# A change to a kernel

A Trainium2 kernel in raw Bass. Each change is traced through the code before it is run; then its result is given, and at the end why.

## The inputs

From the reference program:

~~~python
kernel_name = 'mk_macaron_d2_jaxref_r8_85de09'
~~~

The reference program's inputs, by name, type and shape:

~~~text
L0_attn_in_features: float32 [4, 512, 128]
L0_attn_q_proj_weight: float32 [128, 128]
L0_attn_k_proj_weight: float32 [128, 128]
L0_attn_v_proj_weight: float32 [128, 128]
L0_attn_o_proj_weight: float32 [128, 128]
L0_ffn_gate_w: float32 [16, 128]
L0_ffn_gate_bias: float32 [16]
L0_ffn_Wg: float32 [16, 64, 128]
L0_ffn_Wu: float32 [16, 64, 128]
L0_ffn_Wd: float32 [16, 128, 64]
L0_ffn_Ws_g: float32 [128, 128]
L0_ffn_Ws_u: float32 [128, 128]
L0_ffn_Ws_d: float32 [128, 128]
L1_attn_Wa: float32 [128, 128]
L1_attn_Wx: float32 [128, 128]
L1_attn_ba: float32 [128]
L1_attn_bx: float32 [128]
L1_attn_Lam: float32 [128]
L1_ffn_wg: float32 [128, 8]
L1_ffn_w1: float32 [8, 128, 512]
L1_ffn_b1: float32 [8, 512]
L1_ffn_w2: float32 [8, 512, 128]
L1_ffn_b2: float32 [8, 128]
~~~

## The kernel

This version passes the check below. Parts that the changes do not touch are left out, as marked.

~~~python
from contextlib import ExitStack
import concourse.bass as bass
from concourse import mybir
F32 = mybir.dt.float32
F32R = mybir.dt.float32r
BF16 = mybir.dt.bfloat16
U32 = mybir.dt.uint32
ALU = mybir.AluOpType
ACT = mybir.ActivationFunctionType
X = mybir.AxisListType.X
XY = mybir.AxisListType.XY
P = 128
B, S = 4, 512
TB = S // P
NT = B * TB
E0, I0, G0, TOPG, TOPK = 16, 64, 4, 2, 4
NH, DH = 16, 8
HG = NH // 4
E1, H1 = 8, 512
CAP = B * S // E1
HC = H1 // P
R_TOK, R_GATE, R_MEAN, R_RSTD, ROW = P, P + 1, P + 2, P + 3, P + 4
EPS = 1e-5
BIG = 1e30
C_ID, C_TRI, C_MASK, C_ME, C_MG, C_NI8, C_E256, C_CQ, C_CK, C_KB, C_TOK = 0, 128, 256, 384, 896, 928, 936, 944, 945, 946, 947
C_N = 963
W_UNIT = (0, 1024, 2048)
W_GATE = 2304
W_N = 2320
Q_OFF, K_OFF, V_OFF, O_OFF, A_OFF, X_OFF, G_OFF, PJ_N = 0, 512, 1024, 1152, 1280, 1408, 1536, 1544
V_LAM, V_BA, V_BX, V_B1 = 0, 1, 2, 3
ST_F0, ST_AT, ST_F1, ST_M0, ST_RG, ST_M1 = range(6)
Q_UNITS = ([(0, 0, 4, P)] + [(1, h, 2, 2 * P) for h in (0, 2)] + [(2, h, 1, 3 * P) for h in range(4)] +
           [(3, h, 1, 4 * P) for h in range(4)])
K_UNITS = ([(0, h, 1, 4 * P) for h in range(4)] + [(1, h, 1, 3 * P) for h in range(4)] +
           [(2, h, 2, 2 * P) for h in (0, 2)] + [(3, 0, 4, P)])
UN = len(K_UNITS)
K_LAST = [max(n for n, u in enumerate(K_UNITS) if u[0] == k) for k in range(TB)]
def build(nc, x_in, wup, wdn, proj, w1, w2, vecs, bias0, b2, consts, out):
    ctx = ExitStack()
    with ctx:
        def sb(name, shape, dt=F32):
            return ctx.enter_context(nc.sbuf_tensor(name, shape, dt))
        def sem(name):
            return ctx.enter_context(nc.semaphore(name))
        xs = sb("xs", [P, NT, ROW])
        xn = sb("xn", [P, NT, P])
        stats = sb("stats", [P, 2, TB, 6])
        veps = sb("veps", [P, 2, TB])
        mhalf = sb("mhalf", [P, TB])
        xh = [sb(f"xh{i}", [P, S], F32R) for i in range(3)]
        xl = [sb(f"xl{i}", [P, S], F32R) for i in range(3)]
        cst = sb("cst", [P, C_N])
        identb = sb("identb", [P, P], BF16)
        maskb = sb("maskb", [P, P], BF16)
        trib = sb("trib", [P, P], BF16)
        onesb = sb("onesb", [P, P], BF16)
        meb = sb("meb", [P, 512], BF16)
        mgb = sb("mgb", [P, 32], BF16)
        arena_f = sb("arena_f", [P, 8192])
        arena_r = sb("arena_r", [P, 8192], F32R)
        stage = arena_f[:, 0:4096]
        wuh = sb("wuh", [P, W_N], F32R)
        wul = sb("wul", [P, W_N], F32R)
        wds = sb("wds", [P, 9, P])
        pjh = sb("pjh", [P, PJ_N], F32R)
        pjl = sb("pjl", [P, PJ_N], F32R)
        w1h, w1l = arena_r[:, 0:4096], arena_r[:, 4096:8192]
        w2s = arena_f[:, 4096:8192].rearrange("p (c m) -> p c m", m=P)
        vec = sb("vec", [P, V_B1 + E1 * HC])
        b0s = sb("b0s", [P, E0])
        b2s = sb("b2s", [P, E1, P])
        sp_t = sb("sp_t", [P, 8])
        sil = sb("sil", [P, 2, 512])
        act = sb("act", [P, 3, 512])
        actT = sb("actT", [P, 2, 512])
        sig = sb("sig", [P, TB * E0])
        sfc = sb("sfc", [P, TB * E0])
        msk = sb("msk", [P, TB * E0])
        gt4 = sb("gt4", [P, 6, TB * G0 * 2])
        cmpg = sb("cmpg", [P, TB, G0, 2, G0], BF16)
        cmpe = sb("cmpe", [P, TB, E0, 2, E0], BF16)
        rank = sb("rank", [P, TB * E0])
        tsum = sb("tsum", [P, 3, TB])
        cw = sb("cw", [P, 2, TB, E0])
        qraw = [sb(f"qraw{i}", [P, S], F32R) for i in range(2)]
        qaug = [sb(f"qaug{i}", [P, S], F32R) for i in range(2)]
        qkh = sb("qkh", [P, S], F32R)
        krow = [sb(f"krow{i}", [P, S], F32R) for i in range(2)]
        kz = [arena_r[:, 2048 * i:2048 * i + 2048].rearrange("p (h s) -> p h s", h=4) for i in range(3)]
        va = [arena_f[:, 4096 + 2048 * i:6144 + 2048 * i].rearrange("p (t h c) -> p t h c", h=NH, c=32)
              for i in range(2)]
        mpad = [sb(f"mpad{i}", [P, TB, P]) for i in range(2)]
        pt = [arena_f[:, S * i:S * i + S] for i in range(8)]
        pair = sb("pair", [P, 2048])
        ots = [pair[:, S * i:S * i + S] for i in range(2)]
        orec = sb("orec", [P, TB, 4])
        oh_, ol_ = sb("oh_", [P, S], F32R), sb("ol_", [P, S], F32R)
        otok = [pair[:, 1024 + S * i:1024 + S * i + S].rearrange("p (t h c) -> p t h c", t=TB, h=NH) for i in range(2)]
        lg, ex, wt, we = (sb(n, [P, 2 * TB, E1]) for n in ("lg", "ex", "wt", "we"))
        t4 = sb("t4", [P, 7, 2 * TB])
        ohb = sb("ohb", [P, NT, E1], BF16)
        idx_s, idx_t = sb("idx_s", [P, NT], U32), sb("idx_t", [P, NT], U32)
        xd = sb("xd", [P, NT, ROW])
        xe = [sil[:, i, 0:CAP].rearrange("p (t d) -> p t d", d=P) for i in range(2)]
        dh, dl = ([x[i][:, 0:CAP] for i in range(2)] for x in (xh, xl))
        hT = [pair[:, 1024 * i:1024 * i + 1024].rearrange("p (c t) -> p c t", c=HC) for i in range(2)]
        eos = [act[:, i, 0:CAP].rearrange("p (t d) -> p t d", d=P) for i in range(2)]
        empty = sb("empty", [P, ROW])
        rr, ii = arena_f[:, 0:2048], arena_f[:, 2048:4096]
        xf = sb("xf", [P, B * S])
        aa = xn[:, :, :].rearrange("p t d -> p (t d)")
        c8, one = sb("c8", [P, 1]), sb("one", [P, 1])
        ps = ctx.enter_context(nc.psum_tensor("ps", [P, 8, 512], F32))
        GU = [ps[:, 2 * i:2 * i + 2, :] for i in range(2)]
        TRB = [ps[:, 4 + i, :] for i in range(2)]
        YB = ps[:, 6, :]
        MB = ps[:, 7, :]
        SL = [ps[:, i, :] for i in range(6)]
        disp = [nc.dram_tensor(f"disp{m}", (E1 * CAP, ROW), F32, kind="Internal").ap() for m in range(2)]
        x_mid = nc.dram_tensor("x_mid", (B * S, P), F32, kind="Internal").ap()
        tok_out = [x_mid, out]
        ident = cst[:, C_ID:C_ID + P]
        def bank(op):
            return MB if at[op] < first_rg or op[0] == "XT" else ps[:, 7 - (at[op] - first_rg) % 4, :]
        in_c, in_x, in_w, in_p, in_v = (sem(n) for n in ("in_c", "in_x", "in_w", "in_p", "in_v"))
        in_w1, in_w2, in_xr = sem("in_w1"), sem("in_w2"), sem("in_xr")
        zeroed = sem("zeroed")
        c_cast = sem("c_cast")
        presets = sem("presets")
        pool_own = sem("pool_own")
        w_hi, w_lo = sem("w_hi"), sem("w_lo")
        dve = sem("dve")
        ln_stat, ln_rstd, ln_xn = sem("ln_stat"), sem("ln_rstd"), sem("ln_xn")
        xt_hi, xt_lo = sem("xt_hi"), sem("xt_lo")
        misc, misc_free = sem("misc"), sem("misc_free")
        up_done, silu_done, mul_done, cw_done = sem("up_done"), sem("silu_done"), sem("mul_done"), sem("cw_done")
        tr_done, at_done, dn_done, y_read = sem("tr_done"), sem("at_done"), sem("dn_done"), sem("y_read")
        routed, sig_done = sem("routed"), sem("sig_done")
        p1_done, p2_done, pv_done = sem("p1_done"), sem("p2_done"), sem("pv_done")
        max_done, exp_done, tri_done, pv_read = sem("max_done"), sem("exp_done"), sem("tri_done"), sem("pv_read")
        kz_in = [sem(f"kz_in{i}") for i in range(3)]
        x_att = sem("x_att")
        o_hi, o_lo = sem("o_hi"), sem("o_lo")
        lg_sub, lg_exp = sem("lg_sub"), sem("lg_exp")
        oh_done, idx_done, scat = sem("oh_done"), sem("idx_done"), sem("scat")
        in_xd = [sem(f"in_xd{e}") for e in range(E1)]
        d_hi, up1, ha, hb, dn1, eo_done = (sem(n) for n in ("d_hi", "up1", "ha", "hb", "dn1", "eo_done"))
        eo_out = [sem(f"eo_out{i}") for i in range(2)]
        gat = [sem(f"gat{b}") for b in range(B)]
        eo_idx, xe_done, kept = sem("eo_idx"), sem("xe_done"), sem("kept")
        rg_mm, rg_sig, rg_a, rg_a2, rg_sq, rg_y = (sem(n) for n in ("rg_mm", "rg_sig", "rg_a", "rg_a2", "rg_sq", "rg_y"))
        lam_abs, lam_exp, lam_done = sem("lam_abs"), sem("lam_exp"), sem("lam_done")
        NG, NU, NF = B * HG, UN * B * HG, 3 * NT
        P_LAG, V_LAG = 14, 18
        STEPS = range(NU + V_LAG)
        side = {}
        def put(key, i, *op):
            side.setdefault((key, i), []).append(op)
        def front(key, i, st, b, steps):
            for n, name in steps:
                put(key, i + n, name, st, b)
        L0_FRONT = [(0, "S"), (2, "A"), (3, "T"), (5, "R"), (6, "r0"), (7, "r1"), (8, "r2"), (9, "r3"), (10, "r4")]
        L1_FRONT = [(0, "S"), (2, "A"), (3, "T"), (4, "R1"), (5, "m1"), (6, "C"), (7, "m2"), (7, "m3")]
        front("pre", 0, ST_F0, 0, L0_FRONT)
        for b in range(1, B):
            front("f0", 3 * TB * (b - 1), ST_F0, b, L0_FRONT)
        for i in range(-30, NU + V_LAG + 20):
            for name, every, shift, count in (("S", UN * HG, -30, B), ("A", UN * HG, -26, B), ("T", UN * HG, -23, B),
                                              ("V", UN * HG, -15, B), ("M", UN, P_LAG - 2, NG), ("Q", UN, -8, NG),
                                              ("K", UN, -6, NG), ("OT", UN, V_LAG + 12, NG),
                                              ("FT", UN * HG, V_LAG + 48, B), ("PO", UN * HG, V_LAG + 52, B)):
                n, rest = divmod(i - shift, every)
                if rest == 0 and 0 <= n < count:
                    if i < 0:
                        put("f0", NF + 2 + i // 2, name, ST_AT, n)
                    elif i < len(STEPS):
                        put("at", i, name, ST_AT, n)
                    else:
                        put("f1", (i - len(STEPS)) // 2, name, ST_AT, n)
        front("at", NU - 2, ST_F1, 0, L0_FRONT[:4] + [(6, "r0"), (7, "r1"), (8, "r2"), (9, "r3"), (10, "r4")])
        for b in range(1, B):
            front("f1", 3 * TB * (b - 1), ST_F1, b, L0_FRONT)
        for b in range(B - 1):
            front("f1", 3 * TB * b + 15, ST_M0, b, L1_FRONT)
        front("m0", 0, ST_M0, B - 1, L1_FRONT)
        RG_ORDER = ("S0 S1 A0 A1 S2 T0 T1 S3 G0 A2 A3 T2 G1 T3 G2 G3 I0 I1 I2 I3 E0 E1 E2 E3 H0 H1 Y0 H2 Y1 H3 "
                    "s0 s1 Y2 Y3 a0 a1 s2 t0 t1 s3 r0 a2 a3 m0 t2 c0 r2 n0 p0 m2 t3 c2 r3 n2 p2 m3 c3 n3 p3").split()
        NAMES = {"Y": "YT", "s": "S", "a": "A", "t": "T", "r": "R1", "m": "m1", "c": "C", "n": "m2", "p": "m3"}
        for i, (name, b) in enumerate(RG_ORDER):
            put("rg", i, NAMES.get(name, name), ST_M1 if name.islower() else ST_RG, int(b))
        def beside(key, i):
            return side.get((key, i), ())
        KEYS = [("pre", 11), ("f0", NF + 3), ("at", len(STEPS)), ("f1", NF + 3), ("m0", 8), ("rg", len(RG_ORDER)), ("m1", 0)]
        nmisc, plan_pe, slots, norms = [], [], [], []
        def use(*op):
            plan_pe.append(op)
            nmisc.append(op)
        for key, count in KEYS:
            for i in range(count):
                if key == "at" and i < NU:
                    slots.append(("P1", i))
                    plan_pe.append(("P1", 0, i))
                for op in beside(key, i):
                    if op[0] == "G":
                        plan_pe.append(op)
                    if op[0] == "S":
                        norms.append(op[1:])
                    if op[0] in ("T", "R", "R1", "C", "V", "Q", "K", "M", "OT", "FT", "PO", "YT"):
                        use(*op)
                if key in ("f0", "f1"):
                    if i < NF:
                        plan_pe.append(("up", int(key[1]), i))
                    if 2 <= i < NF + 2:
                        plan_pe.append(("tr", int(key[1]), i - 2))
                    if i >= 3:
                        plan_pe.append(("y", int(key[1]), i - 3))
                if key == "at":
                    if 0 <= i - P_LAG < NU:
                        slots.append(("P2", i - P_LAG))
                        plan_pe.append(("P2", 0, i - P_LAG))
                    g, n = divmod(i - V_LAG, UN)
                    if i >= V_LAG and n in K_LAST:
                        plan_pe.append(("PV", 0, TB * g + K_LAST.index(n)))
            if key in ("m0", "m1"):
                for e in range(-1, E1 + 1):
                    if e + 1 < E1:
                        use("XT", int(key[1]), e + 1)
                    if 0 <= e < E1:
                        plan_pe.append(("U1", int(key[1]), e))
                    if e >= 1:
                        plan_pe.append(("D1", int(key[1]), e - 1))
        at = {op: i for i, op in enumerate(nmisc)}
        first_rg = at["T", ST_RG, 0]
        ln = {op: i for i, op in enumerate(norms)}
        part = {op: 2 if op[0] == ST_M0 else op[1] % 2 for op in norms}
        C_CASTS = 5 + 2
        PRESETS = 1 + 1 + 2 + 2 + 1
        hi_at = {op: i for i, op in enumerate(op for op in nmisc if op[0] in "TQK")}
        block = ctx.enter_context(nc.Block())
        def tile(st, b, j):
            return xn[:, TB * b + j, :]
        def sum_unit(j):
            return TB * (j // UN) + K_UNITS[j % UN][0]
        def router_tiles(st, b):
            return slice(TB * b, TB * b + (2 * TB if (st, b) == (ST_M1, 0) else TB))
        def router_step(st, b):
            return b if st == ST_M0 else B + max(b - 1, 0)
        def norm_apply(engine, st, b):
            engine.wait_ge(ln_rstd, ln[st, b] + 1)
            for j in range(TB):
                x = xs[:, TB * b + j, :]
                ins = engine.tensor_scalar(tile(st, b, j), x[:, 0:P], x[:, R_MEAN:R_RSTD],
                                           x[:, R_RSTD:ROW], ALU.subtract, ALU.mult)
            ins.then_inc(ln_xn, 1)
        @block.sync
        def _(sp):
            xv = x_in.rearrange("(t p) d -> p t d", p=P)
            sp.dma_start(xs[:, 0:TB, 0:P], xv[:, 0:TB, :]).then_inc(in_x, 16)
            sp.dma_start(cst[:, :], consts).then_inc(in_c, 16)
            sp.dma_start(stage[:, 0:W_N], wup).then_inc(in_w, 16)
            sp.dma_start(b0s[:, :], bias0.partition_broadcast(P)).then_inc(in_v, 16)
            sp.dma_start(vec[:, :], vecs).then_inc(in_v, 16)
            sp.dma_start(wds[:, :, :], wdn).then_inc(in_p, 16)
            sp.dma_start(xs[:, TB:NT, 0:P], xv[:, TB:NT, :]).then_inc(in_xr, 16)
            sp.dma_start(b2s[:, :, :], b2.partition_broadcast(P)).then_inc(in_v, 16)
            sp.wait_ge(presets, PRESETS)
            for m in range(2):
                sp.dma_start(disp[m].rearrange("(t p) d -> p t d", p=P),
                             empty[:, :].unsqueeze(1).broadcast_to([P, NT, ROW])).then_inc(zeroed, 16)
            sp.wait_ge(w_lo, 1)
            sp.dma_start(stage[:, 0:PJ_N], proj).then_inc(in_w, 16)
            def key_rows(g):
                sp.wait_ge(misc_free, at["K", ST_AT, g] + 1)
                if g >= 3:
                    sp.wait_ge(p2_done, UN * (g - 2))
                for h in range(4):
                    r = slice(32 * h, 32 * h + 32)
                    sp.dma_start(kz[g % 3][r, h, :].bitcast(F32), krow[g % 2][r, :].bitcast(F32)).then_inc(kz_in[g % 3], 16)
            for g in range(NG):
                key_rows(g)
            sp.wait_ge(pv_done, TB * NG)
            sp.dma_start(stage, w1).then_inc(in_w1, 16)
            sp.dma_start(w2s, w2).then_inc(in_w2, 16)
            def by_token(dram, b):
                return dram[S * b:S * b + S, :].rearrange("(t p) d -> p t d", p=P)
            for m in range(2):
                for b in range(B):
                    if m == 0:
                        sp.wait_ge(y_read, NT + TB * (b + 1))
                    else:
                        sp.wait_ge(misc_free, at["YT", ST_RG, b] + 1)
                    sp.dma_start(by_token(tok_out[m], b), xs[:, TB * b:TB * b + TB, 0:P]).then_inc(kept, 16)
                for e in range(E1):
                    sp.wait_ge(scat, 16 * NT * (m + 1))
                    n = CAP // P
                    sp.dma_start(xd[:, n * e:n * e + n, :],
                                 disp[m][CAP * e:CAP * e + CAP, :].rearrange("(t p) d -> p t d", p=P)).then_inc(in_xd[e], 16)
                for i in range(2):
                    sp.wait_ge(eo_out[i], 16 * NT // 2 * (m + 1))
                if m == 0:
                    for b in range(B):
                        sp.dma_start(xs[:, TB * b:TB * b + TB, 0:P], by_token(x_mid, b)).then_inc(gat[b], 16)
            sp.wait_ge(kept, 16 * 2 * B)
        @block.gpsimd
        def _(pool):
# ... lines 307 to 310 left out
            def power(st, b):
                L = ln[st, b]
                pool.wait_ge(ln_stat, L + 1)
                pool.tensor_tensor(xs[:, TB * b:TB * b + TB, R_RSTD], veps[:, L % 2, :], mhalf[:, :],
                                   ALU.pow).then_inc(ln_rstd, 1)
            def square(b):
                sl = slice(S * b, S * b + S)
                pool.wait_ge(rg_a, b + 1)
                pool.tensor_tensor(rr[:, sl], aa[:, sl], aa[:, sl], ALU.mult).then_inc(rg_a2, 1)
            def weigh(s, i):
                t, k = divmod(i, 3)
                if k == 2:
                    return
                n = NF * s + i
                pool.wait_ge(mul_done, n + 1)
                pool.wait_ge(routed, B * s + t // TB + 1)
                a = act[:, n % 3, :].rearrange("p (e i) -> p e i", i=I0)
                c = cw[:, (t // TB) % 2, t % TB, 8 * k:8 * k + 8].unsqueeze(2).broadcast_to([P, 8, I0])
                pool.tensor_tensor(a, a, c, ALU.mult).then_inc(cw_done, 1)
            def diagonal(j):
                _, _, nh, w = K_UNITS[j % UN]
                pool.wait_ge(exp_done, j + 1)
                d = pt[j % 8][:, 0:nh * w].rearrange("p (h q) -> p h q", h=nh)[:, :, 0:P]
                pool.affine_select(out=d, in_=d, compare_op=ALU.is_ge, fill=0.0, base=0,
                                   pattern=[[0, nh], [1, P]], channel_multiplier=-1).then_inc(tri_done, 1)
            def dispatch(st, b):
                m = 0 if st == ST_M0 else 1
                pool.wait_ge(idx_done, router_step(st, b) + 1)
                if m == 0 and b == 0:
                    pool.wait_ge(zeroed, 32)
                tiles = router_tiles(st, b)
                for t in range(tiles.start, tiles.stop):
                    pool.indirect_dma_start(
                        out=disp[m], out_offset=bass.IndirectOffsetOnAxis(ap=idx_s[:, t:t + 1], axis=0),
                        in_=xs[:, t, :], in_offset=None,
                        bounds_check=E1 * CAP - 1, oob_is_err=False).then_inc(scat, 16)
            def collect(m):
                pool.wait_ge(kept, 16 * B * (m + 1))
                for e in range(E1):
                    pool.wait_ge(eo_done, E1 * m + e + 1)
                    pool.wait_ge(eo_idx, E1 * m + e + 1)
                    for t in range(CAP // P):
                        n = CAP // P * e + t
                        pool.indirect_dma_start(
                            out=tok_out[m], out_offset=bass.IndirectOffsetOnAxis(ap=idx_t[:, n:n + 1], axis=0),
                            in_=eos[e % 2][:, t, :], in_offset=None,
                            bounds_check=B * S - 1, oob_is_err=False).then_inc(eo_out[e % 2], 16)
            def besides(key, i):
                for name, st, b in beside(key, i):
                    if name == "S":
                        power(st, b)
                    if name == "A" and st in (ST_RG, ST_M1):
                        norm_apply(pool, st, b)
                    if name == "m3":
                        dispatch(st, b)
                    if name == "E":
                        square(b)
            for key, count in KEYS:
                for i in range(count):
                    besides(key, i)
                    if key in ("f0", "f1") and i < NF:
                        weigh(int(key[1]), i)
                    if key == "at" and 0 <= i - P_LAG < NU:
                        diagonal(i - P_LAG)
                if key == "pre":
                    pool.memset(arena_r[:, 0:6144].bitcast(F32), 0.0).then_inc(presets, 1)
# ... lines 377 to 386 left out
        def _(sc):
            def split_hi(dst, src, wait, value):
                sc.wait_ge(wait, value)
                sc.copy(dst, src).then_inc(w_hi, 1)
# ... lines 391 to 396 left out
            def hi(st, b):
                L = ln[st, b]
                sc.wait_ge(misc, at["T", st, b] + 1)
                rows_t = bank(("T", st, b))
                ins = sc.copy(xh[part[st, b]][:, :], rows_t)
                if st == ST_RG:
                    ins = sc.copy(xf[:, S * b:S * b + S], rows_t)
                ins.then_inc(xt_hi, 1)
            def scores(st, b):
                s = 0 if st == ST_F0 else 1
                sc.wait_ge(misc, at["R", st, b] + 1)
                if b or s:
                    sc.wait_ge(routed, B * s + b)
                sc.activation(sig[:, :], MB[:, 0:TB * E0], ACT.Sigmoid).then_inc(misc_free, 1)
            def silu(s, i):
                n = 3 * NT * s + i
                w = 512 if i % 3 < 2 else P
                sc.wait_ge(up_done, n + 1)
                if n >= 2:
                    sc.wait_ge(mul_done, n - 1)
                sc.activation(sil[:, n % 2, 0:w], GU[n % 2][:, 0, 0:w], ACT.Silu).then_inc(silu_done, 1)
            def evac(s, i):
                n = 3 * NT * s + i
                w = 512 if i % 3 < 2 else P
                sc.wait_ge(tr_done, n + 1)
                if n >= 2:
                    sc.wait_ge(dn_done, n - 1)
                sc.copy(actT[:, n % 2, 0:w], TRB[n % 2][:, 0:w]).then_inc(at_done, 1)
            def exp_unit(j):
                _, _, nh, w = K_UNITS[j % UN]
                k = slots.index(("P2", j))
                src = SL[k % 6].rearrange("p (h q) -> p h q", h=nh)[:, :, 0:w]
                sc.wait_ge(p2_done, j + 1)
                if j >= 8:
                    sc.wait_ge(pv_done, sum_unit(j - 8) + 1)
                sc.activation(pt[j % 8][:, 0:nh * w].rearrange("p (h q) -> p h q", h=nh), src, ACT.Exp,
                              scale=DH ** -0.5).then_inc(exp_done, 1)
            def besides(key, i):
                for name, st, n in beside(key, i):
# ... lines 436 to 440 left out
                    if name == "V":
# ... lines 442 to 444 left out
                        if n >= 2:
                            sc.wait_ge(pv_done, TB * HG * (n - 1))
                        sc.copy(va[n % 2][:, :, :, 0:DH],
                                MB.rearrange("p (t h c) -> p t h c", h=NH, c=DH)).then_inc(misc_free, 1)
                    if name == "Q":
                        sc.wait_ge(misc, at[op] + 1)
# ... lines 451 to 479 left out
            def sums(g):
                sc.wait_ge(pv_done, TB * g + TB)
                if g >= 2:
                    sc.wait_ge(misc, at["OT", ST_AT, g - 2] + 1)
                sc.copy(ots[g % 2], YB).then_inc(pv_read, 1)
            def moe(m):
                def relu(e):
                    n = E1 * m + e
                    sc.wait_ge(up1, n + 1)
                    if n >= 2:
                        sc.wait_ge(dn1, n - 1)
                    for c in range(2):
                        ins = sc.activation(hT[e % 2][:, c, :], GU[e % 2][:, 0, CAP * c:CAP * c + CAP], ACT.Relu,
                                            bias=vec[:, V_B1 + HC * e + c:V_B1 + HC * e + c + 1])
                    ins.then_inc(ha, 1)
# ... lines 495 to 500 left out
            for key, count in KEYS:
                for i in range(count):
# ... lines 503 to 516 left out
                    if key == "at":
                        if 0 <= i - P_LAG < NU:
                            exp_unit(i - P_LAG)
                        if i >= V_LAG and (i - V_LAG) % UN == UN - 1:
                            sums((i - V_LAG) // UN)
                if key in ("m0", "m1"):
                    moe(int(key[1]))
        @block.vector
        def _(v):
            steps = [0]
            def did(ins):
                steps[0] += 1
                ins.then_inc(dve, 1)
            def settle():
                v.wait_ge(dve, steps[0])
            def link(ins):
                did(ins)
                settle()
# ... lines 535 to 537 left out
            def split_lo(dst, src, high, count):
                v.wait_ge(w_hi, count)
                v.tensor_tensor(dst, src, high.bitcast(F32), ALU.subtract).then_inc(w_lo, 1)
            def norm_stats(st, b):
                L = ln[st, b]
                for j in range(TB):
                    did(v.bn_stats(stats[:, L % 2, j, :], xs[:, TB * b + j, 0:P]))
                settle()
                for j in range(TB):
                    did(v.bn_aggr(xs[:, TB * b + j, R_MEAN:ROW], stats[:, L % 2, j, :]))
                settle()
                if L >= 2:
                    v.wait_ge(ln_rstd, L - 1)
                v.tensor_scalar(veps[:, L % 2, :], xs[:, TB * b:TB * b + TB, R_RSTD], EPS, None, ALU.add).then_inc(ln_stat, 1)
            def half_in(st, b):
                L = ln[st, b]
                v.wait_ge(ln_xn, L + 1)
                sl = slice(TB * b, TB * b + TB)
                did(v.scalar_tensor_tensor(xs[:, sl, 0:P], xn[:, sl, :], 0.5, xs[:, sl, 0:P], ALU.mult, ALU.add))
            def lo(st, b):
                L = ln[st, b]
                v.wait_ge(xt_hi, hi_at["T", st, b] + 1)
                v.tensor_tensor(xl[part[st, b]][:, :], bank(("T", st, b)), xh[part[st, b]][:, :].bitcast(F32),
                                ALU.subtract).then_inc(misc_free, 1)
            def compare(cmp, vals, n, groups):
                other = vals.unsqueeze(2).broadcast_to([P, groups, n, n])
                own = vals.unsqueeze(3).broadcast_to([P, groups, n, n])
                did(v.tensor_tensor(cmp[:, :, :, 0, :], other, own, ALU.is_gt))
                did(v.tensor_tensor(cmp[:, :, :, 1, :], other, own, ALU.is_ge))
            def tally(cmp, n, mask, dst, groups):
                flat = cmp.rearrange("p t e a f -> p t (e a f)")
                link(v.tensor_tensor(flat, flat, mask.unsqueeze(1).broadcast_to([P, groups, 2 * n * n]), ALU.mult))
                did(v.tensor_reduce(dst, cmp.rearrange("p t e a f -> p (t e) (a f)"), X, ALU.add))
            def rank_of(cmp, vals, n, mask, dst, groups):
                compare(cmp, vals, n, groups)
                settle()
                tally(cmp, n, mask, dst, groups)
                settle()
# ... lines 576 to 582 left out
            def group_scores(st, b):
                v.wait_ge(misc_free, at["R", st, b] + 1)
                link(v.tensor_tensor(sf.rearrange("p (t e) -> p t e", e=E0), sig[:, :].rearrange("p (t e) -> p t e", e=E0),
                                     b0s[:, :].unsqueeze(1).broadcast_to([P, TB, E0]), ALU.add))
                did(v.tensor_tensor(mx, q[:, :, 0:2], q[:, :, 2:4], ALU.max))
                link(v.tensor_tensor(mn, q[:, :, 0:2], q[:, :, 2:4], ALU.min))
                did(v.tensor_tensor(t1, mx[:, :, 0], mx[:, :, 1], ALU.max))
                did(v.tensor_tensor(t2, mx[:, :, 0], mx[:, :, 1], ALU.min))
                link(v.tensor_tensor(t3, mn[:, :, 0], mn[:, :, 1], ALU.max))
                link(v.tensor_tensor(t2, t2, t3, ALU.max))
                did(v.tensor_tensor(gs, t1, t2, ALU.add))
            def group_mask():
                settle()
                rank_of(cmpg, gs.rearrange("p (t g) -> p t g", g=G0), G0, mgb[:, :], grk, TB)
                link(v.tensor_scalar(gmk, grk, float(TOPG), None, ALU.is_lt))
                did(v.tensor_scalar(t1, gmk, -1.0, BIG, ALU.add, ALU.mult))
                link(v.tensor_tensor(mq, q, gmk.unsqueeze(2).broadcast_to([P, ng, 4]), ALU.mult))
                did(v.tensor_tensor(mq, mq, t1.unsqueeze(2).broadcast_to([P, ng, 4]), ALU.add))
            def weights(st, b):
                nb = (0 if st == ST_F0 else B) + b
                settle()
                link(v.scalar_tensor_tensor(rank[:, :], rank[:, :], float(TOPK), sig[:, :], ALU.is_lt, ALU.mult))
                link(v.tensor_reduce(tsum[:, 0, :], r3, X, ALU.add))
                link(v.tensor_scalar(tsum[:, 1, :], tsum[:, 0, :], 1e-20, None, ALU.add))
                link(v.reciprocal(tsum[:, 2, :], tsum[:, 1, :]))
                if nb >= 2:
                    v.wait_ge(cw_done, 2 * TB * (nb - 1))
                v.scalar_tensor_tensor(cw[:, b % 2, :, :], r3, 2.5, tsum[:, 2, :].unsqueeze(2).broadcast_to([P, TB, E0]),
                                       ALU.mult, ALU.mult).then_inc(routed, 1)
            def mul(s, i):
                n = 3 * NT * s + i
                w = 512 if i % 3 < 2 else P
                v.wait_ge(silu_done, n + 1)
                if n >= 3:
                    v.wait_ge(tr_done, n - 2)
                v.tensor_tensor(act[:, n % 3, 0:w], sil[:, n % 2, 0:w], GU[n % 2][:, 1, 0:w], ALU.mult).then_inc(mul_done, 1)
            def add_y(s, t):
                v.wait_ge(dn_done, 3 * NT * s + 3 * t + 3)
                v.scalar_tensor_tensor(xs[:, t, 0:P], YB[:, 0:P], 0.5, xs[:, t, 0:P], ALU.mult, ALU.add).then_inc(y_read, 1)
            def max_unit(i):
                g, n = divmod(i, UN)
                q, h0, nh, w = Q_UNITS[n]
                src = SL[slots.index(("P1", i)) % 6].rearrange("p (h k) -> p h k", h=nh)[:, :, 0:w]
                v.wait_ge(p1_done, i + 1)
                if n == 0 and g >= 2:
                    v.wait_ge(misc, at["M", ST_AT, g - 2] + 1)
                dst = mpad[g % 2][:, q, :].rearrange("p (h c) -> p h c", h=4)[:, h0:h0 + nh, 24]
                v.tensor_reduce(dst, src, X, ALU.max, negate=True).then_inc(max_done, 1)
            def rows(name, g, dst, column):
                v.wait_ge(xt_hi, hi_at[name, ST_AT, g] + 1)
                v.scalar_tensor_tensor(dst, qkh[:, :].bitcast(F32), cst[:, column:column + 1], MB,
                                       ALU.mult, ALU.add).then_inc(misc_free, 1)
            def besides(key, i):
                for name, st, n in beside(key, i):
# ... lines 637 to 666 left out
                    if name == "M":
                        v.wait_ge(misc, at[op] + 1)
                        if n >= 2:
                            v.wait_ge(p2_done, UN * (n - 1))
                        v.tensor_tensor(qaug[n % 2][:, :], qraw[n % 2][:, :].bitcast(F32), MB,
                                        ALU.add).then_inc(misc_free, 1)
                    if name == "Q":
                        if n >= 2:
                            v.wait_ge(p1_done, UN * (n - 1))
                        rows("Q", n, qraw[n % 2][:, :], C_CQ)
                    if name == "K":
                        if n >= 2:
                            v.wait_ge(kz_in[(n - 2) % 3], 64 * ((n - 2) // 3 + 1))
                        rows("K", n, krow[n % 2][:, :], C_CK)
                    if name == "OT":
                        v.wait_ge(misc, at[op] + 1)
                        if n % HG == 0 and n >= 2 * HG:
                            v.wait_ge(misc, at["FT", ST_AT, n // HG - 2] + 1)
                        o = MB.rearrange("p (t h c) -> p t h c", t=TB, c=32)
                        link(v.reciprocal(orec[:, :, :], o[:, :, :, DH]))
                        hg = n % HG
                        v.tensor_tensor(otok[(n // HG) % 2][:, :, 4 * hg:4 * hg + 4, :], o[:, :, :, 0:DH],
                                        orec[:, :, :].unsqueeze(3).broadcast_to([P, TB, 4, DH]),
                                        ALU.mult).then_inc(misc_free, 1)
                    if name == "FT":
                        v.wait_ge(o_hi, n + 1)
                        v.tensor_tensor(ol_[:, :], MB, oh_[:, :].bitcast(F32), ALU.subtract).then_inc(misc_free, 1)
                    if name in ("PO", "YT"):
                        v.wait_ge(misc, at[op] + 1)
                        sl = slice(TB * n, TB * n + TB)
                        v.tensor_tensor(xs[:, sl, 0:P], xs[:, sl, 0:P], bank(op).rearrange("p (t d) -> p t d", d=P),
                                        ALU.add).then_inc(misc_free, 1)
                    if name == "I":
                        sl = slice(S * n, S * n + S)
# ... lines 701 to 709 left out
            def settle_xs(st, b):
                if st == ST_AT:
                    v.wait_ge(y_read, TB * (b + 1))
                if st == ST_F1:
                    v.wait_ge(misc_free, at["PO", ST_AT, b] + 1)
                if st == ST_M0:
                    v.wait_ge(y_read, NT + TB * (b + 1))
                if st == ST_RG:
                    v.wait_ge(gat[b], 16)
                if st == ST_M1:
                    v.wait_ge(misc_free, at["YT", ST_RG, b] + 1)
            t_mx, t_sm, t_wm, t_pos, t_base, t_slot, t_off = (t4[:, n, :] for n in range(7))
            def router(st, b):
                bl = router_tiles(st, b)
                w = bl.stop - bl.start
                return bl, w, [P, w, E1], lambda x: x[:, 0:w].unsqueeze(2).broadcast_to([P, w, E1])
            def first_choice(st, b):
# ... lines 727 to 731 left out
                v.wait_ge(lg_sub, router_step(st, b) + 1)
                v.engine_nop().then_inc(misc_free, 1)
                ni = cst[:, C_NI8:C_NI8 + E1].unsqueeze(1).broadcast_to(wide)
                link(v.scalar_tensor_tensor(wt[:, 0:w, :], lg[:, 0:w, :], 0.0, ni, ALU.is_ge, ALU.mult))
# ... lines 736 to 741 left out
            def gates(st, b):
                bl, w, wide, each = router(st, b)
                v.wait_ge(lg_exp, router_step(st, b) + 1)
                link(v.tensor_reduce(t_sm[:, 0:w], ex[:, 0:w, :], X, ALU.add))
                link(v.reciprocal(t_sm[:, 0:w], t_sm[:, 0:w]))
                did(v.tensor_scalar(xs[:, bl, R_GATE], t_sm[:, 0:w], 0.5, None, ALU.mult))
            def positions(st, b):
                bl, w, wide, each = router(st, b)
                v.wait_ge(misc, at["C", st, b] + 1)
                before = bank(("C", st, b))[:, 0:w * E1].rearrange("p (t e) -> p t e", e=E1)
                link(v.tensor_tensor(wt[:, 0:w, :], before, ohb[:, bl, :], ALU.mult))
                v.engine_nop().then_inc(misc_free, 1)
                link(v.tensor_reduce(t_pos[:, 0:w], wt[:, 0:w, :], X, ALU.add))
                did(v.tensor_tensor(t_slot[:, 0:w], t_pos[:, 0:w], t_base[:, 0:w], ALU.add))
                link(v.tensor_scalar(t_off[:, 0:w], t_pos[:, 0:w], float(CAP), 2.0 * E1 * CAP, ALU.is_ge, ALU.mult))
                v.tensor_tensor(idx_s[:, bl], t_off[:, 0:w], t_slot[:, 0:w], ALU.add).then_inc(idx_done, 1)
            def moe(m):
                def relu(e):
                    n = E1 * m + e
                    v.wait_ge(up1, n + 1)
                    if n >= 2:
                        v.wait_ge(dn1, n - 1)
                    for c in range(2, HC):
                        ins = v.tensor_scalar(hT[e % 2][:, c, :], GU[e % 2][:, 1, CAP * (c - 2):CAP * (c - 1)],
                                              vec[:, V_B1 + HC * e + c:V_B1 + HC * e + c + 1], 0.0, ALU.add, ALU.max)
                    ins.then_inc(hb, 1)
                def result(e):
                    n = E1 * m + e
                    v.wait_ge(dn1, n + 1)
                    if n >= 2:
                        v.wait_ge(eo_out[e % 2], 32 * (n // 2))
                    for t in range(CAP // P):
                        x = xd[:, CAP // P * e + t, :]
                        ins = v.scalar_tensor_tensor(eos[e % 2][:, t, :], TRB[e % 2][:, P * t:P * t + P],
                                                     x[:, R_GATE:R_MEAN], x[:, 0:P], ALU.mult, ALU.add)
                    ins.then_inc(eo_done, 1)
# ... lines 778 to 793 left out
                for e in range(-1, E1 + 2):
                    if e + 1 < E1:
                        v.wait_ge(d_hi, E1 * m + e + 2)
                        v.tensor_tensor(dl[(e + 1) % 2][:, :], MB[:, 0:CAP], dh[(e + 1) % 2][:, :].bitcast(F32),
                                        ALU.subtract).then_inc(misc_free, 1)
                    if e + 2 < E1:
                        rows_in(e + 2)
# ... lines 801 to 807 left out
            def magnitude():
                v.wait_ge(in_v, 48)
                link(v.tensor_scalar(neg, lam, -1.0, None, ALU.mult))
                v.tensor_tensor(mag, lam, neg, ALU.max).then_inc(lam_abs, 1)
# ... lines 812 to 821 left out
                link(v.tensor_scalar(q8, neg, 0.0, None, ALU.max))
                link(v.scalar_tensor_tensor(q8, a, 2.0, q8, ALU.mult, ALU.add))
                v.tensor_scalar(c8[:, :], q8, -8.0, None, ALU.mult).then_inc(lam_done, 1)
            v.wait_ge(in_x, 16)
            besides("pre", 0)
            besides("pre", 2)
            besides("pre", 3)
            split_lo(wul[:, :], stage[:, 0:W_N], wuh[:, :], 1)
            magnitude()
            v.wait_ge(c_cast, C_CASTS)
            for i in range(4, 11):
                besides("pre", i)
            for key, count in KEYS[1:]:
                for i in range(count):
                    if key == "at" and i < NU:
                        max_unit(i)
                    besides(key, i)
                    if key == "f0" and i == 11:
                        split_lo(pjl[:, :], stage[:, 0:PJ_N], pjh[:, :], 2)
                    if key == "f1" and i in (21, 24, 27, 30):
                        n = i // 3 - 7
                        c = slice(1024 * n, 1024 * n + 1024)
                        split_lo(w1l[:, c], stage[:, c], w1h[:, c], 3 + n)
                    if key in ("f0", "f1"):
                        if i < NF:
                            mul(int(key[1]), i)
                        if i >= 3 and i % 3 == 2:
                            settle()
                            add_y(int(key[1]), i // 3 - 1)
                    if key == "at" and i == 16:
                        softplus()
                if key in ("m0", "m1"):
                    moe(int(key[1]))
        @block.tensor
        def _(pe):
            def three(dst, ah, al, bh, bl, start=True, stop=True):
                pe.matmul(dst, ah, bh, start=start, stop=False)
                pe.matmul(dst, al, bh, start=False, stop=False)
                return pe.matmul(dst, ah, bl, start=False, stop=stop)
            def free_bank(op):
                k = at[op]
                if k == first_rg:
                    pe.wait_ge(eo_done, E1)
                if k >= first_rg + 4 and op[0] != "XT":
                    pe.wait_ge(misc_free, k - 3)
                elif k:
                    pe.wait_ge(misc_free, k)
            def T(st, b):
                L = ln[st, b]
                free_bank(("T", st, b))
                pe.wait_ge(ln_xn, L + 1)
                for j in range(TB):
                    ins = pe.transpose(bank(("T", st, b))[:, P * j:P * j + P], tile(st, b, j), ident)
                ins.then_inc(misc, 1)
            def R(st, b):
                L = ln[st, b]
                free_bank(("R", st, b))
                for j in range(TB):
                    sl = slice(P * j, P * j + P)
                    ins = three(MB[:, E0 * j:E0 * j + E0], xh[part[st, b]][:, sl], xl[part[st, b]][:, sl],
                                wuh[:, W_GATE:W_N], wul[:, W_GATE:W_N])
                ins.then_inc(misc, 1)
            def up(s, i):
                st = ST_F1 if s else ST_F0
                n = 3 * NT * s + i
                t, k = divmod(i, 3)
                b, j = divmod(t, TB)
                L = ln[st, b]
                w = 512 if k < 2 else P
                sl = slice(P * j, P * j + P)
                if n >= 2:
                    pe.wait_ge(mul_done, n - 1)
                if s == 1 and i < 2:
                    pe.wait_ge(max_done, NU)
                    pe.wait_ge(exp_done, NU)
                for h in range(2):
                    c = slice(W_UNIT[k] + w * h, W_UNIT[k] + w * h + w)
                    ins = three(GU[n % 2][:, h, 0:w], xh[part[st, b]][:, sl], xl[part[st, b]][:, sl], wuh[:, c], wul[:, c])
                ins.then_inc(up_done, 1)
            def tr(s, i):
                n = 3 * NT * s + i
                k = i % 3
                t = i // 3
                if k < 2:
                    pe.wait_ge(cw_done, 2 * NT * s + 2 * t + k + 1)
                else:
                    pe.wait_ge(mul_done, n + 1)
                if n >= 2:
                    pe.wait_ge(at_done, n - 1)
                for c in range(4 if k < 2 else 1):
                    ins = pe.transpose(TRB[n % 2][:, P * c:P * c + P], act[:, n % 3, P * c:P * c + P], ident)
                ins.then_inc(tr_done, 1)
            def y(s, i):
                n = 3 * NT * s + i
                t, k = divmod(i, 3)
                pe.wait_ge(at_done, n + 1)
                if k == 0 and NT * s + t:
                    pe.wait_ge(y_read, NT * s + t)
                if k == 0 and s == 1 and t == 0:
                    pe.wait_ge(pv_read, NG)
                for c in range(4 if k < 2 else 1):
                    ins = pe.matmul(YB[:, 0:P], actT[:, n % 2, P * c:P * c + P], wds[:, 4 * k + c, :],
                                    start=(k == 0 and c == 0), stop=(k == 2))
                ins.then_inc(dn_done, 1)
            def V(st, b):
                free_bank(("V", st, b))
                for j in range(TB):
                    sl = slice(P * j, P * j + P)
                    ins = three(MB[:, sl], xh[part[st, b]][:, sl], xl[part[st, b]][:, sl], pjh[:, V_OFF:V_OFF + P], pjl[:, V_OFF:V_OFF + P])
                ins.then_inc(misc, 1)
            def QK(name, st, g):
                b = g // HG
                free_bank((name, st, g))
                o = (Q_OFF if name == "Q" else K_OFF) + P * (g % HG)
                three(MB, pjh[:, o:o + P], pjl[:, o:o + P], xh[part[st, b]][:, :], xl[part[st, b]][:, :]).then_inc(misc, 1)
            def M(st, g):
                free_bank(("M", st, g))
                pe.wait_ge(max_done, UN * (g + 1))
                for q in range(TB):
                    ins = pe.transpose(MB[:, P * q:P * q + P], mpad[g % 2][:, q, :], ident)
                ins.then_inc(misc, 1)
            def slot(op):
                k = slots.index(op)
                if k >= 6:
                    name, n = slots[k - 6]
                    pe.wait_ge(max_done if name == "P1" else exp_done, n + 1)
                return SL[k % 6]
            def P1(_, i):
                g, n = divmod(i, UN)
                q, h0, nh, w = Q_UNITS[n]
                if i == 0:
                    pe.wait_ge(mul_done, NF)
                    pe.wait_ge(at_done, NF)
                    pe.wait_ge(y_read, NT)
                if n == 0:
                    pe.wait_ge(misc_free, at["K", ST_AT, g] + 1)
                    pe.wait_ge(kz_in[g % 3], 64 * (g // 3 + 1))
                dst = slot(("P1", i))
                step = S // nh
                for h in range(nh):
                    o = step * h
                    pe.matmul(dst[:, o:o + w], qraw[g % 2][:, P * q:P * q + P], kz[g % 3][:, h0 + h, 0:w],
                              start=True, stop=False)
                    ins = pe.matmul(dst[:, o + w - P:o + w], identb[:, :], maskb[:, :], start=False, stop=True)
                ins.then_inc(p1_done, 1)
            def P2(_, i):
                g, n = divmod(i, UN)
                k, h0, nh, w = K_UNITS[n]
                if n == 0:
                    pe.wait_ge(misc_free, at["M", ST_AT, g] + 1)
                dst = slot(("P2", i))
                step = S // nh
                for h in range(nh):
                    ins = pe.matmul(dst[:, step * h:step * h + w], kz[g % 3][:, h0 + h, P * k:P * k + P],
                                    qaug[g % 2][:, S - w:S], start=True, stop=True)
                ins.then_inc(p2_done, 1)
            def PV(_, i):
                g, k = divmod(i, TB)
                b, hg = divmod(g, HG)
                w = S - P * k
                if k == 0 and g:
                    pe.wait_ge(pv_read, g)
                if k == 0 and hg == 0:
                    pe.wait_ge(misc_free, at["V", ST_AT, b] + 1)
                pe.wait_ge(tri_done, UN * g + K_LAST[k] + 1)
                for n, (tile_, h0, nh, _) in enumerate(K_UNITS):
                    for h in range(nh if tile_ == k else 0):
                        r = 32 * (h0 + h)
                        ins = pe.matmul(YB[r:r + 32, P * k:S], va[b % 2][:, k, 4 * hg + h0 + h, :],
                                        pt[(UN * g + n) % 8][:, w * h:w * h + w], start=(k == 0), stop=(k == TB - 1),
                                        tile_position=(0, r))
                ins.then_inc(pv_done, 1)
            def OT(st, g):
                free_bank(("OT", st, g))
                pe.wait_ge(pv_read, g + 1)
                for q in range(TB):
                    ins = pe.transpose(MB[:, P * q:P * q + P], ots[g % 2][:, P * q:P * q + P], ident)
                ins.then_inc(misc, 1)
            def FT(st, b):
                free_bank(("FT", st, b))
                for q in range(TB):
                    ins = pe.transpose(MB[:, P * q:P * q + P],
                                       otok[b % 2][:, q, :, :].rearrange("p h c -> p (h c)"), ident)
                ins.then_inc(misc, 1)
            def PO(st, b):
                free_bank(("PO", st, b))
                o = slice(O_OFF, O_OFF + P)
                for j in range(TB):
                    sl = slice(P * j, P * j + P)
                    ins = three(MB[:, sl], oh_[:, sl], ol_[:, sl], pjh[:, o], pjl[:, o])
                ins.then_inc(misc, 1)
            def R1(st, b):
                L = ln[st, b]
                free_bank(("R1", st, b))
                tiles = router_tiles(st, b)
                pe.wait_ge(misc_free, at["T", st, tiles.stop // TB - 1] + 1)
                for t in range(tiles.start, tiles.stop):
                    n = part[st, t // TB]
                    sl = slice(P * (t % TB), P * (t % TB) + P)
                    o = E1 * (t - tiles.start)
                    ins = three(bank(("R1", st, b))[:, o:o + E1], xh[n][:, sl], xl[n][:, sl],
                                pjh[:, G_OFF:G_OFF + E1], pjl[:, G_OFF:G_OFF + E1])
                ins.then_inc(misc, 1)
            def C(st, b):
                free_bank(("C", st, b))
                pe.wait_ge(oh_done, router_step(st, b) + 1)
                tiles = router_tiles(st, b)
                w = tiles.stop - tiles.start
                sums = bank(("C", st, b))
                pe.matmul(sums[:, 0:w * E1], trib[:, :], ohb[:, tiles, :].rearrange("p t e -> p (t e)"),
                          start=True, stop=False)
                for t in range(tiles.stop - 1):
                    first = max(t + 1 - tiles.start, 0)
                    ins = pe.matmul(sums[:, first * E1:w * E1], onesb[:, :],
                                    ohb[:, t, :].unsqueeze(1).broadcast_to([P, w - first, E1]),
                                    start=False, stop=(t == tiles.stop - 2))
                ins.then_inc(misc, 1)
            def XT(m, e):
                free_bank(("XT", m, e))
                pe.wait_ge(xe_done, E1 * m + e + 1)
                for t in range(CAP // P):
                    ins = pe.transpose(MB[:, P * t:P * t + P], xe[e % 2][:, t, :], ident)
                ins.then_inc(misc, 1)
            def U1(m, e):
                n = E1 * m + e
                pe.wait_ge(misc_free, at["XT", m, e] + 1)
                if n >= 2:
                    pe.wait_ge(ha, n - 1)
                    pe.wait_ge(hb, n - 1)
                if n == 0:
                    pe.wait_ge(w_lo, 6)
                for c in range(HC):
                    o = slice(H1 * e + P * c, H1 * e + P * c + P)
                    ins = three(GU[e % 2][:, c // 2, CAP * (c % 2):CAP * (c % 2) + CAP], w1h[:, o], w1l[:, o],
                                dh[e % 2][:, :], dl[e % 2][:, :])
                ins.then_inc(up1, 1)
            def D1(m, e):
                n = E1 * m + e
                pe.wait_ge(ha, n + 1)
                pe.wait_ge(hb, n + 1)
                if n >= 2:
                    pe.wait_ge(eo_done, n - 1)
                if n == 0:
                    pe.wait_ge(in_w2, 16)
                for t in range(CAP // P):
                    for c in range(HC):
                        ins = pe.matmul(TRB[e % 2][:, P * t:P * t + P], hT[e % 2][:, c, P * t:P * t + P],
                                        w2s[:, HC * e + c, :], start=(c == 0), stop=(c == HC - 1))
                ins.then_inc(dn1, 1)
            def G(st, b):
                pe.wait_ge(misc_free, at["T", ST_RG, b] + 1)
                if b >= 2:
                    pe.wait_ge(rg_sig, b - 1)
                for k, o in ((0, A_OFF), (1, X_OFF)):
                    ins = three(GU[b % 2][:, k, :], pjh[:, o:o + P], pjl[:, o:o + P], xh[part[st, b]][:, :], xl[part[st, b]][:, :])
                ins.then_inc(rg_mm, 1)
            def YT(st, b):
                free_bank(("YT", ST_RG, b))
                pe.wait_ge(rg_y, b + 1)
                for j in range(TB):
                    c = S * b + P * j
                    ins = pe.transpose(bank(("YT", st, b))[:, P * j:P * j + P], rr[:, c:c + P], ident)
                ins.then_inc(misc, 1)
            pe.wait_ge(in_c, 16)
            STEP = {"T": T, "R": R, "up": up, "tr": tr, "y": y, "V": V, "M": M, "P1": P1, "P2": P2, "PV": PV, "OT": OT,
                    "FT": FT, "PO": PO, "R1": R1, "C": C, "XT": XT, "U1": U1, "D1": D1, "G": G, "YT": YT}
            for name, st, n in plan_pe:
                if name == "R" and (st, n) == (ST_F0, 0):
                    pe.wait_ge(w_lo, 1)
                if name == "y" and (st, n) == (0, 0):
                    pe.wait_ge(in_p, 16)
# ... lines 1093 to 1106 left out
    for n, at in ((E0, C_ME), (G0, C_MG)):
# ... lines 1108 to 1118 left out
def kernel(**inputs):
# ... lines 1120 to 1129 left out
    def heads(w):
        w = w.T.reshape(P, NH, 1, DH)
        return np.concatenate([w, w, w, np.zeros_like(w)], 2).reshape(P, NH * 32)
# ... lines 1133 to 1143 left out
    for name, v in laid.items():
        v = np.ascontiguousarray(v)
        arrays[f"in_{name}"] = v
        args.append(nc.dram_tensor(f"in_{name}", v.shape, mybir.dt.from_np(v.dtype), kind="ExternalInput").ap())
    out = nc.dram_tensor("out_x", (B * S, P), F32, kind="ExternalOutput").ap()
# ... lines 1149 to 1152 left out
~~~

## The check

Each version is built for the chip and then run in the instruction-level simulator with its race detector on. The run must end, and the outputs must be finite and agree with the reference within bounds. A version can fail by a data race, a semaphore race, a deadlock, NaN or inf, wrong values, a read of memory that it has not written, or a refusal by the build. The simulator fills memory that was never written with NaN and refuses most reads of bytes that still belong to an earlier tile. The race detector takes semaphore waits and drains, with what follows from them, as order. Queue order serves between TensorE's matmuls and transposes, except in the row-tile case below; on another engine it does not order a compute instruction's write after an earlier compute instruction's read, whatever the distance. It also counts as data races, when nothing orders them, two engines on one PSUM bank and 32-partition quadrant, reads included; two matmuls from different row tiles of one tiling mode into one bank and quadrant; and two Pool instructions in which different Q7 cores both read or both write the same 16 partitions, the cores being counted from each operand's start partition. A wait on an engine's compute instruction covers its earlier compute instructions. Most reads of SBUF or PSUM bytes last written under another tensor's name are refused, padding included.

## Change 1, to the kernel above

~~~diff
--- before.py
+++ after.py
@@ -167,8 +167,8 @@
             front("f0", 3 * TB * (b - 1), ST_F0, b, L0_FRONT)
         for i in range(-30, NU + V_LAG + 20):
             for name, every, shift, count in (("S", UN * HG, -30, B), ("A", UN * HG, -26, B), ("T", UN * HG, -23, B),
-                                              ("V", UN * HG, -15, B), ("M", UN, P_LAG - 2, NG), ("Q", UN, -8, NG),
-                                              ("K", UN, -6, NG), ("OT", UN, V_LAG + 12, NG),
+                                              ("V", UN * HG, -15, B), ("M", UN, P_LAG - 2, NG), ("Q", UN, -6, NG),
+                                              ("K", UN, -8, NG), ("OT", UN, V_LAG + 12, NG),
                                               ("FT", UN * HG, V_LAG + 48, B), ("PO", UN * HG, V_LAG + 52, B)):
                 n, rest = divmod(i - shift, every)
                 if rest == 0 and 0 <= n < count:
~~~

### Trace

1. The diff has one hunk, in the schedule table. "Q" moves from shift -8 to -6 and "K" from -6 to -8. Touched: the positions `at[...]` of Q and K in `nmisc`, hence the `misc`/`misc_free` values on bank 7 (`MB`), the `hi_at` order, and when `qkh`, `qraw`, `krow` and `kz` are written. No shape, name or buffer size changes.

2. Positions. `K_UNITS` has 4+4+2+1 entries, so UN = 11 and NG = 16.
 - K for group g is now at step 11g-8 and Q at 11g-6; before, Q came first.
 - For g = 0, `put("f0", NF + 2 + i // 2, ...)` gives K at NF-2 and Q at NF-1.
 - For g = 1, K is at "at" step 3 and Q at step 5.
 - For g = 2, they are at 14 and 16.
 - Other `use` ops of `ST_AT`: M at 12+11g, OT from 30, T at 21, 65, 109, V at 29 and later, FT from 66, PO from 70. Nothing lies between steps 3 and 5, so at[Q,1] = at[K,1]+1.

3. Does the shared chain still count? `nmisc`, `at` and `hi_at` are all recomputed from the new order, and each engine walks the same `beside` lists. `QK` still calls `free_bank`, so K's `misc_free` increment precedes Q's matmul on MB. `rows` waits for `hi_at[name, ST_AT, g] + 1`, which follows the new order. The Scalar side of Q and K is partly left out. The printed chain on MB closes.

4. Could the earlier K wait in a cycle? DVE's K for n >= 2 waits `kz_in[(n - 2) % 3]`, which belongs to key rows of group n-2. From g = 3 that DMA waits `p2_done, UN * (g - 2)`. For n = 5 at step 47, group 3 needs p2_done 11, and P2(10) sits at step 24 in `plan_pe`. That is earlier work. Q's `p1_done, UN * (n - 1)` is now asked later, so it is easier to meet. No cycle shows.

5. Who guards PE's read of `qraw` in P1? The reader is `pe.matmul(dst[:, o:o + w], qraw[g % 2][:, P * q:P * q + P], kz[g % 3]...)`. Its waits at n == 0 are `misc_free, at["K", ST_AT, g] + 1` and `kz_in[g % 3], 64 * (g // 3 + 1)`. The writer is DVE's `rows("Q", n, qraw[n % 2][:, :], C_CQ)`, which raises misc_free to at[Q]+1. With K last, the K wait covered Q too. Now at[K]+1 is reached before Q's write. The kz_in DMA waits only `misc_free, at["K", ST_AT, g] + 1`, so it does not cover Q either. Does some other wait cover it?

6. Trip g = 0: `P1` with i == 0 also waits `mul_done, NF`. DVE runs `besides("f0", NF-1)`, holding Q of group 0, before `mul(0, NF-1)`, whose increment makes mul_done NF. That closes g = 0.

7. Trip g = 1: P1(11) reads `qraw[1]`.
 - PE's plan from step 5 is P1(5), K/Q placement ending with Q1, then P1(6) to P1(11). Steps 6 to 10 hold no `use` op, so no `free_bank` intervenes.
 - P2 begins at step 14 and PV at 18 or later, so neither adds a wait.
 - `slot`: index 11 takes slots[5] = ("P1", 5), so it waits max_done >= 6, which is `max_unit(5)`.
 - DVE at step 5 runs `max_unit(5)` first, then `besides`, where Q1 is written. So max_done 6 lies before that write; only max_done 7 would cover it, and P1(12) is the first to ask for that.
 - The Q1 matmul on PE precedes P1(11) in queue order, but that says nothing of the DVE result derived from it.
 The write of `qraw[1]` and the read by P1(11) are therefore unordered.

8. Later trips. For g = 2, T at step 21 calls `free_bank` with k = at[Q,2]+1 before P1(22), which closes it. For g = 3, V at 29 and OT at 30 come between Q (27) and P1(33). For g >= 4, OT at 11g-3 always comes between Q at 11g-6 and P1. So g = 1 is the only open trip.

9. Could a left-out line close g = 1? The tail of PE's plan loop is partly left out; its printed waits concern special first steps, and nothing printed gives a wait for Q1. The Trainium skill's architecture page states that engines run in parallel and synchronize only through semaphores, so DVE and PE have no implicit order here.

10. Weighing: no build rule is touched and no cycle was found. The fault that remains is the unordered DVE write of `qraw[1]` against TensorE's read in P1(11). It stands whatever the timing, since the detector goes by waits. The forecast is a data race.

Verdict before the run: it fails with a data race (chance of passing: 4 in 100).

### Result

The version failed with a data race.

~~~text
RaceCondition: Single-core race (core 0)
READ(qraw1) without proper synchronization with prior op WRITE(qraw1) which is DVE instruction #254, but this READ is only synchronized with DVE instructions through #253.
Prior Instruction I-3063 : DVE TensorScalarPtr wait:S[xt_hi]>=9 out=[dt.float32r@qraw1_set:[[512, 128], [1, 512]]] in=[dt.float32@qkh_set:[[512, 128], [1, 512]], dt.float32@cst_set+944:[[963, 128], [1, 1]], dt.float32@ps_set+3584:[[4096, 128], [1, 512]]] op0=AluOpType.mult reverse0=False op1=AluOpType.add reverse1=False apply_transpose=False is_tensor_scalar_addr=False is_scalar_tensor_tensor=True is_tensor_tensor_scan=False negate_second_output=False  update:S[misc_free]++1
Current Instruction I-5864 :  PE Matmult wait:S[max_done]>=6 out=[dt.float32@ps_set+2560:[[4096, 128], [1, 128]]] in=[dt.float32r@arena_r_set+2048:[[8192, 128], [1, 128]], dt.float32r@qraw1_set:[[512, 128], [1, 128]]] start_tensor_calc=True stop_tensor_calc=False tile_size=(128, 128) tile_position=(0, 0) 
~~~

## Trying a fix

Step 7 found this: I-3063 is the Q write of group 1 into `qraw1`, and I-5864 is P1(11), waiting `max_done` >= 6, which covers DVE only to #253. P1 must wait for Q, now last; that wait also covers K and serves every group.

~~~diff
--- before.py
+++ after.py
@@ -955,5 +955,5 @@
                     pe.wait_ge(y_read, NT)
                 if n == 0:
-                    pe.wait_ge(misc_free, at["K", ST_AT, g] + 1)
+                    pe.wait_ge(misc_free, at["Q", ST_AT, g] + 1)
                     pe.wait_ge(kz_in[g % 3], 64 * (g // 3 + 1))
                 dst = slot(("P1", i))
~~~

The wait for at[Q]+1 is met only after the DVE write of `qraw`, and K's increment comes before it on the same chain. Q of group g is issued at step 11g-6, before P1(11g), and its DVE part needs no P1 of group g, so no cycle arises. The `kz_in` wait still covers the key rows. The remaining risk is an order that left-out Scalar lines relied on for `qkh`, which is small since both names take the same path. Chance of passing: 93 in 100.

The patched version passed the check.

The run confirms that waiting for Q clears the reported race, and that no other fault shows in the simulator; the patched version was not run on a chip. The patch cures the fault: TensorE waits for the write that it reads. It gives up nothing of the change, since K still goes first and its key-row DMA still starts on K's increment. The printed code shows no other place to mend.

## Why change 1 failed

The deciding rule comes from the check: a read on one engine needs a wait that covers the write on another. The Trainium skill's architecture page says that engines run in parallel unless a semaphore intervenes, and calls unsynced access to the same memory a real hazard. A chip could therefore read `qraw[1]` too early (not run).

Before the change Q came first, so P1's wait for K covered it through the `free_bank` chain on `MB`.

The trace in hindsight. The forecast was right, and step 7 decided it.

Step 5 says the DMA "waits only `misc_free, at["K", ST_AT, g] + 1`". From g = 3 it also waits `p2_done, UN * (g - 2)`, as step 4 noted. For g = 1 the sentence holds, and neither that wait nor P1's wait on `kz_in` covers Q.

Step 8's closures recount correctly: T at 21 before P1(22), V at 29 before P1(33), OT at 11g-3 from g = 4.

Step 9 rested partly on left-out lines of the plan loop. The message settles that doubt for g = 1. The pass of the patched version agrees with step 4, which found no cycle.

To carry over. When two producers on one chained semaphore swap order, check every consumer that waits only for the formerly later one. Test the early trips separately, where intervening waits that hide the gap later may not yet exist.
